# A change to a kernel

A Trainium2 kernel in raw Bass. Each change is traced through the code before it is run; then its result is given, and at the end why.

## The inputs

From the reference program:

~~~python
kernel_name = 'mk_seq_postln_d2_jaxref_r8_347a53'
~~~

The reference program's inputs, by name, type and shape:

~~~text
L0_attn_x: float32 [16, 256, 128]
L0_attn_ln1_g: float32 [128]
L0_attn_ln1_b: float32 [128]
L0_attn_w_qkv: float32 [128, 384]
L0_attn_b_qkv: float32 [384]
L0_attn_w_out: float32 [128, 128]
L0_attn_b_out: float32 [128]
L0_attn_ln2_g: float32 [128]
L0_attn_ln2_b: float32 [128]
L0_attn_w1: float32 [128, 512]
L0_attn_b1: float32 [512]
L0_attn_w2: float32 [512, 128]
L0_attn_b2: float32 [128]
L0_ffn_gate_weight: float32 [8, 128]
L0_ffn_w1: float32 [8, 512, 128]
L0_ffn_b1: float32 [8, 512]
L0_ffn_w2: float32 [8, 128, 512]
L0_ffn_b2: float32 [8, 128]
L1_attn_Wq: float32 [128, 128]
L1_attn_Wk: float32 [128, 128]
L1_attn_Wv: float32 [128, 128]
L1_attn_Wo: float32 [128, 128]
L1_attn_bo: float32 [128]
L1_ffn_gate_w: float32 [128, 8]
L1_ffn_w1: float32 [8, 128, 512]
L1_ffn_b1: float32 [8, 512]
L1_ffn_w2: float32 [8, 512, 128]
L1_ffn_b2: float32 [8, 128]
~~~

## The kernel

This version passes the check below. Parts that the changes do not touch are left out, as marked.

~~~python
import concourse.bass as bass
from concourse import mybir
from contextlib import ExitStack
P = 128
NB, TB, C = 16, 256, 128
T = NB * TB
NT = T // P
H, HD = 16, 8
BK = 64
E, F = 8, 512
FB = F // P
CT = 512
NC_ = T // CT
# ... lines 14 to 16 left out
ROW = C + 6
ROWS_OF = T
BLANKS = 9
NROWS = BLANKS * NC_ * 4 * P
BLANK = 131360.0
BLOCK = 2 * P
NBLK = (2 * T + E * (BLOCK - 1)) // BLOCK
WS = 64.0
# ... lines 25 to 37 left out
class Tally:
    def __init__(self, eng, sem, per, b):
        self.eng, self.sem, self.per, self.b, self.n = eng, sem, per, b, 0
    def inc(self, ins):
        ins.then_inc(self.sem, 1)
        self.n += 1
    def wait(self):
        self.eng.wait_ge(self.sem, self.b * self.per + self.n)
    def link(self, ins):
        self.inc(ins)
        self.wait()
class Turn:
    def __init__(self, i, off):
        self.n, self.p, self.half = i * 2 + off, off % 2, i + off // 2
        self.first = isinstance(i, int) and i * 2 + off < 1
        self.early = isinstance(i, int) and i * 2 + off < 2
def wait(eng, sem, value):
    if isinstance(value, int) and value <= 0:
        return
    eng.wait_ge(sem, value)
# ... lines 58 to 67 left out
    def sb(self, name, shape, dt=F32):
        return self.ctx.enter_context(self.nc.sbuf_tensor(f"{self.tag}__{name}", shape, dt))
    def ps(self, name, shape, dt=F32):
        return self.ctx.enter_context(self.nc.psum_tensor(f"{self.tag}__{name}", shape, dt))
    def sem(self, name):
        self.sems.append(self.nc.alloc_semaphore(f"{self.tag}__{name}"))
        return self.sems[-1]
PACKS = {
# ... lines 76 to 82 left out
    "d32": (F32, (("b1", ((E + 1) * FB,)), ("cols", (4,)), ("b2", (E,)), ("bitf", (15,)), ("bits", (45,)))),
# ... lines 84 to 103 left out
PARTS_0 = [
    [("scores", 2, 0), ("vproj", 2, 0), ("shift", 3, 1), ("lift", 1, 0), ("weights", 3, 0), ("values", 4, 3),
# ... lines 106 to 113 left out
def parts_0(step):
    for s in range(NB + STAGES_0 - 1):
        for part in PARTS_0:
            for what, stage, k in part:
                if what == "lift":
                    if s > 0:
# ... lines 120 to 126 stand in the diff
        wq, wk, wv, wo = f32["wq"], f32["wk"], f32["wv"], f32["wo"]
        cols = f32["cols"]
# ... lines 129 to 134 stand in the diff
        half = m.sb("half", [P, 2])
        rstd = m.sb("rstd", [P, 2])
        hn = m.sb("hn", [P, 2, C])
# ... lines 138 to 159 left out
        loaded = m.sem("loaded")
# ... lines 161 to 165 left out
        rstd_done = m.sem("rstd_done")
        pool_ln = m.sem("pool_ln")
        passed_pool, passed_dve = m.sem("passed_pool"), m.sem("passed_dve")
        hn_done = m.sem("hn_done")
# ... lines 170 to 196 left out
        def _(sp):
            sp.dma_start(x[:, 0:4, :], d["x"][:, 0:4, :]).then_inc(x_first, 16)
            for dst, src in ((a32[:], d["a32"]), (ident[:], d["ident"]), (a16[:], d["a16"]), (abf[:], d["abf"]),
                             (bo[:], d["b_out"].to_broadcast([P, C])), (bv[:], d["b_v"]),
                             (ks[0][:, :, 0:BK], d["kpad"]), (ks[1][:, :, 0:BK], d["kpad"]),
                             (ks[2][:, :, 0:BK], d["kpad"]),
# ... lines 203 to 208 stand in the diff
            for v in va:
                pool.memset(v[:], 0.0)
            pool.memset(hT[:, 0:BK], 0.0)
            pool.memset(mpad[:], 0.0).then_inc(cleared, 1)
            pool.wait_ge(cleared, 1)
# ... lines 214 to 219 stand in the diff
                    pool.wait_ge(var_done, n + 1)
                    settle(pool, passed_pool)
                    t = Tally(pool, pool_ln, 1, n)
                    t.link(pool.tensor_scalar(rstd[:], mv[:, :, 1], EPS, 1.0, ALU.add, ALU.mult))
                    pool.tensor_tensor(rstd[:], rstd[:], half[:], ALU.pow).then_inc(rstd_done, 1)
                if what == "norm":
                    rows_landed(pool, n)
                    for a in range(2):
                        ins = pool.tensor_tensor(keep["xs"][:, 2 * n + a, :], x[:, 2 * n + a, :], bo[:], ALU.add)
# ... lines 229 to 239 left out
        def _(act):
            act.wait_ge(loaded, 16 * LOADS)
            act.wait_ge(cleared, 4)
            def step(what, n, k):
                if what == "lift":
# ... lines 245 to 278 left out
        def _(dve):
            dve.wait_ge(loaded, 16 * LOADS)
            dve.wait_ge(cleared, 4)
            def step(what, n, k):
                if what == "stats":
                    rows_landed(dve, n)
                    wait(dve, rstd_done, n)
                    t = Tally(dve, ln, 3, n)
                    for a in range(2):
                        t.inc(dve.bn_stats(st[:, a, :], x[:, 2 * n + a, :]))
                    t.wait()
                    settle(dve, passed_dve)
                    t.inc(dve.bn_aggr(mv[:, 0, :], st[:, 0, :]))
                    dve.bn_aggr(mv[:, 1, :], st[:, 1, :]).then_inc(var_done, 1)
                if what == "norm":
                    wait(dve, lift_full, n)
                    dve.wait_ge(rstd_done, n + 1)
                    dve.tensor_scalar(hn[:, 0, :], x[:, 2 * n, :], mv[:, 0, 0:1], rstd[:, 0:1],
                                      ALU.subtract, ALU.mult)
                    dve.tensor_scalar(hn[:, 1, :], x[:, 2 * n + 1, :], mv[:, 1, 0:1], rstd[:, 1:2],
                                      ALU.subtract, ALU.mult).then_inc(hn_done, 1)
                if what == "low":
                    dve.wait_ge(high_done, n + 1)
                    for a in range(2):
                        ins = dve.scalar_tensor_tensor(out=low[:, a, :], in0=WA[:, a * TB:(a + 1) * TB],
                                                       scalar=cols[:, 2 + a:3 + a], in1=high[:, a, :],
                                                       op0=ALU.add, op1=ALU.subtract)
# ... lines 306 to 317 left out
                if what == "mpad":
# ... lines 319 to 323 left out
                    dve.tensor_tensor(mpad[:, k, :, :, 25], mx[:, k], mpad[:, k, :, :, 24],
                                      ALU.subtract).then_inc(mpad_done, 1)
                if what == "shift":
                    dve.wait_ge(mt_full, n * 2 + k + 1)
                    wait(dve, st_full, n * 8 - 4 + 4 * k)
                    dve.tensor_tensor(q2[:, k], qs[n % 2][:, :, k * P:(k + 1) * P], MT,
                                      ALU.subtract).then_inc(mt_free, 1)
                if what == "back":
# ... lines 332 to 337 left out
                    ins = dve.tensor_tensor(ob[n % 2][:, k, :].rearrange("p (a g e) -> p g a e", a=4, g=4),
                                            o4[:, :, :, 0:HD], rc4[:, :, :, None].to_broadcast([P, 4, 4, HD]),
                                            ALU.mult)
                    ins.then_inc(back_free, 1)
                if what == "output":
# ... lines 343 to 345 left out
                    x1, xs = keep["x1"][:, 2 * n:2 * n + 2, :], keep["xs"][:, 2 * n:2 * n + 2, :]
                    t.inc(dve.tensor_tensor(x1, WB[:, 0:TB].rearrange("p (t c) -> p t c", t=2), xs, ALU.add))
                    t.wait()
                    dve.tensor_tensor(xs, x1, x[:, 2 * n:2 * n + 2, :], ALU.add).then_inc(x1_done, 1)
            parts_0(step)
        @block.tensor
        def _(pe):
            pe.wait_ge(loaded, 16 * LOADS)
# ... lines 354 to 357 left out
            def step(what, n, k):
                if what == "lift":
                    wait(pe, lift_free, n)
                    wait(pe, proj_free, min(n * 4 - 1, NB * 4))
                    if n < NB:
                        pe.wait_ge(hn_done, n + 1)
                        for a in range(2):
                            ins = pe.transpose(WA[:, a * P:(a + 1) * P], hn[:, a, :], ident[:])
# ... lines 366 to 454 left out
M_JOBS = NC_
PAIRS_0 = NC_ * E
JOBS = M_JOBS + PAIRS_0
COUNT_0 = M_JOBS + 2
ROUNDS = 15
FOLD_0 = COUNT_0 + ROUNDS + 6
SPARE = 6
G_RING = 8
BEGIN, END = -4, JOBS + 3
def job(s):
    return ("m", s, 0) if s < M_JOBS else ("e", (s - M_JOBS) // E, (s - M_JOBS) % E)
def is_pair(s):
    return M_JOBS <= s < JOBS
# ... lines 468 to 475 stand in the diff
        out += [(s, s - 1)]
        if raw_pair(s) is not None:
            out += [(s, raw_pair(s))]
    return out
def places_0():
# ... lines 481 to 483 left out
    opens = {j for k, j in enumerate(order) if all(chunk(i) != chunk(j) for i in order[:k])}
    closes = {j: s for k, (s, j) in enumerate(folds_0()) if all(chunk(i) != chunk(j) for i in order[k + 1:])}
    ended = {s + 1: chunk(j) for j, s in closes.items()}
    return place, opens, set(closes), ended
def uses_0(ended):
    left, right = [], []
    for s in range(BEGIN, END):
        if 0 <= s - 1 < M_JOBS:
            left.append(("post", s - 1))
        if s in ended:
            left.append(("epost", ended[s]))
        if 0 <= s - 2 < M_JOBS:
            right.append(("turn", s - 2))
            left.append(("logits", s - 2))
        if 0 <= s + 3 < M_JOBS:
            right.append(("lift", s + 3))
        if 0 <= s - COUNT_0 <= ROUNDS + 1:
            left.append(("sum", s - COUNT_0))
        if s == COUNT_0 + ROUNDS + 2:
            left.append(("gates", 0))
    return {u: k for k, u in enumerate(left)}, {u: k for k, u in enumerate(right)}
def dense_0(nc, d, keep, gates, rows):
    with ExitStack() as ctx:
        m = Mem(nc, ctx, "d")
        d32, f32 = unpacked(m, "d32")
        b1, cols, b2, bitf = f32["b1"], f32["cols"], f32["b2"], f32["bitf"]
        bits = f32["bits"].bitcast(U32)
        xh, xl = m.sb("xh", [P, T], F16), m.sb("xl", [P, T], F16)
        w1h, w1l, w2h, w2l = (m.sb(n, [P, (E + 1) * FB * P], F16) for n in ("w1h", "w1l", "w2h", "w2l"))
        stage = m.sb("stage", [P, 2, 2, FB * P])
        hf = m.sb("hf", [P, 2, FB, CT])
# ... lines 515 to 521 stand in the diff
        st0 = m.sb("st0", [P, 4, 6])
        mv0 = m.sb("mv0", [P, 4, 2])
        rstd0 = m.sb("rstd0", [P, 4])
        st = m.sb("st", [P, 4, 6])
        mv = m.sb("mv", [P, 4, 2])
        rstd = m.sb("rstd", [P, 4])
        r = m.sb("r", [P, 4, C])
        hn = m.sb("hn", [P, 4, C])
        h2 = m.sb("h2", [P, CT])
# ... lines 531 to 538 stand in the diff
        below = m.sb("below", [P, 3, N])
        ones = m.sb("ones", [P, P])
        cnt = m.sb("cnt", [P, 3])
        neg = m.sb("neg", [P, 1])
# ... lines 543 to 548 left out
        add = m.sb("add", [P, 1], U32)
        kth = m.sb("kth", [P, 1])
        gt = m.sb("gt", [P, N])
        gT = m.sb("gT", [P, 2, P])
        HB = m.ps("HB", [P, 4, CT])
# ... lines 554 to 560 stand in the diff
        s_ = {n: m.sem(n) for n in names.split()}
        for p in range(2):
            s_["wl%d" % p] = m.sem("wl%d" % p)
        for p in range(G_RING):
            s_["g_in%d" % p] = m.sem("g_in%d" % p)
        place, opens, closes, ended = places_0()
        left, right = uses_0(ended)
        order = [j for _, j in folds_0()]
        xa, xs, x1, ident = keep["xa"], keep["xs"], keep["x1"], keep["ident"]
        def toks(c):
            return slice(c * CT, (c + 1) * CT)
# ... lines 572 to 576 left out
        def raw(s):
            i = s - M_JOBS
# ... lines 579 to 581 left out
            v = (x1 if i < NC_ else xs)[:, tiles(i % NC_), :]
            return v.rearrange("p a c -> p (a c)")
        def left_full(eng, *use):
            eng.wait_ge(s_["pb_full"], left[use] + 1)
        def right_full(eng, *use):
            eng.wait_ge(s_["qb_full"], right[use] + 1)
        block = ctx.enter_context(nc.Block())
        @block.sync
        def _(sp):
            sp.dma_start(d32[:], d["d32"]).then_inc(s_["loaded"], 16)
            for j in range(E + 1):
                wait(sp, s_["w_done"], j - 1)
# ... lines 594 to 604 stand in the diff
            sp.wait_ge(s_["sent"], 16)
            for k, j in enumerate(order):
                _, c, e = job(j)
# ... lines 608 to 617 stand in the diff
            for s in range(BEGIN, END):
                c = s + 2
                if 0 <= c < M_JOBS:
                    pool.wait_ge(s_["xh0_done"], c + 1)
                    pool.tensor_tensor(xl[:, toks(c)], h2[:], xh[:, toks(c)], ALU.subtract).then_inc(s_["xl0_done"], 1)
                if 0 <= s - 1 < M_JOBS or s in ended:
# ... lines 624 to 626 left out
                    t.link(pool.tensor_scalar(rstd[:], mv[:, :, 1], EPS, 1.0, ALU.add, ALU.mult))
                    pool.tensor_tensor(rstd[:], rstd[:], half[:], ALU.pow).then_inc(s_["rstd_done"], 1)
                    done += 1
                c = s + 4
                if 0 <= c < M_JOBS:
                    pool.wait_ge(s_["var0_done"], c + 1)
                    settle(pool, s_["passed_pool"])
                    t = Tally(pool, s_["pool0"], 1, c)
                    t.link(pool.tensor_scalar(rstd0[:], mv0[:, :, 1], EPS, 1.0, ALU.add, ALU.mult))
                    pool.tensor_tensor(rstd0[:], rstd0[:], half[:], ALU.pow).then_inc(s_["rstd0_done"], 1)
                c = s - 2
                if 0 <= c < M_JOBS:
                    pool.wait_ge(s_["xh1_done"], c + 1)
                    pool.tensor_tensor(xl[:, toks(c)], xT[:], xh[:, toks(c)], ALU.subtract).then_inc(s_["xl1_done"], 1)
        @block.scalar
        def _(act):
            act.wait_ge(s_["loaded"], 16)
            def hidden(j):
# ... lines 645 to 647 left out
                for f in range(FB):
# ... lines 649 to 651 left out
                    act.activation(hf[:, q, f], HB[:, f], gelu, scale=1.0 / WS,
# ... lines 653 to 658 left out
            def split(j):
                act.wait_ge(s_["wl%d" % (j % 2)], 32 * (j // 2 + 1))
                e = (j + E) % (E + 1)
                for a, w in enumerate((w1h, w2h)):
                    ins = act.activation(w[:, e * CT:(e + 1) * CT], stage[:, j % 2, a], ACT.Copy, scale=WS)
                ins.then_inc(s_["w_high"], 1)
            for s in range(BEGIN, END):
                c = s - 1
                if 0 <= c < M_JOBS:
                    act.wait_ge(s_["y_full"], c + 1)
                    wait(act, s_["pb_full"], left[("post", c - 2)] + 1 if c >= 2 else 0)
                    act.activation(accm[:, c % 2], YB[:, c % 2], ACT.Identity, scale=1.0 / WS,
                                   bias=cols[:, 2:3]).then_inc(s_["yf%d" % (c % 2)], 1)
                c = s + 2
                if 0 <= c < M_JOBS:
                    right_full(act, "lift", c)
                    wait(act, s_["xl0_done"], c)
                    act.activation(h2[:], QB[:], ACT.Identity, scale=cols[:, 0:1],
                                   bias=cols[:, 1:2]).then_inc(s_["qb_free"], 1)
                    act.wait_ge(s_["qb_free"], right[("lift", c)] + 1)
                    act.activation(xh[:, toks(c)], h2[:], ACT.Copy).then_inc(s_["xh0_done"], 1)
                if s == BEGIN:
# ... lines 681 to 684 left out
                if 0 <= c < M_JOBS:
                    right_full(act, "turn", c)
# ... lines 687 to 692 left out
                if 0 <= s - 4 < E:
                    split(s - 3)
        @block.vector
# ... lines 696 to 703 stand in the diff
            sums = Tally(dve, s_["fold_own"], 0, 0)
            def low(j, i):
                q, f = j % 2, slice(2 * i, 2 * i + 2)
                dve.wait_ge(s_["hi_done"], 2 * j + i + 1)
                wait(dve, s_["y_full"], j - 1)
                dve.tensor_tensor(hl[:, q, f], hf[:, q, f], hh[:, q, f], ALU.subtract).then_inc(s_["lo%d_done" % i], 1)
            def count(n):
# ... lines 711 to 713 left out
                ins.then_inc(s_["counted"], 1)
            def search(k):
                if k == 0:
                    own.wait()
                    dve.tensor_scalar(below[:, 0], L, 0.0, None, ALU.is_lt, ALU.add,
                                      accum_out=cnt[:, 0:1]).then_inc(s_["counted"], 1)
                    return
                left_full(dve, "sum", k - 1)
                if k == 1:
                    dve.tensor_scalar(neg[:], PB[:, 0:1], float(KEEP_FROM), None,
# ... lines 724 to 729 left out
                elif k <= ROUNDS + 1:
                    dve.tensor_scalar(fits[:], PB[:, 0:3], rank[:], None, ALU.is_le, ALU.add,
# ... lines 732 to 735 left out
                if k <= ROUNDS:
                    own.link(dve.tensor_tensor(cand[:], found[:].to_broadcast([P, 3]), bits[:, 3 * k - 3:3 * k],
                                               ALU.bitwise_or))
                    count(3)
                elif k == ROUNDS + 1:
                    own.link(dve.tensor_scalar(cand[:, 0:1], found[:], 1, None, ALU.bitwise_or))
                    count(1)
                else:
                    dve.tensor_scalar(add[:], PB[:, 0:1], rank[:], None, ALU.is_le).then_inc(s_["pb_free"], 1)
# ... lines 745 to 748 left out
                    dve.scalar_tensor_tensor(out=gt[:].rearrange("p (e t) -> p e t", e=E), in0=Let, scalar=kth[:],
                                             in1=Let, op0=ALU.is_ge, op1=ALU.mult).then_inc(s_["counted"], 1)
            def fold(j):
# ... lines 752 to 758 stand in the diff
                    dve.wait_ge(s_["y_full"], j + 1)
                    ins = dve.scalar_tensor_tensor(out=to, in0=YB[:, j % 2], scalar=b2s[:, e:e + 1],
                                                   in1=G[:, k % G_RING], op0=ALU.add, op1=ALU.mult)
# ... lines 762 to 764 left out
                    dve.wait_ge(s_["yf%d" % (j % 2)], j // 2 + 1)
                    dve.sem_inc(s_["g_used"], 1)
                else:
# ... lines 768 to 774 stand in the diff
                    else:
                        sums.link(ins)
            closed = 0
            for s in range(BEGIN, END):
                c = s - 3
                if 0 <= c < M_JOBS:
                    left_full(dve, "logits", c)
                    ins = dve.tensor_copy(keep["logits"][:, tiles(c), :],
                                          PB[:, 0:4 * E].rearrange("p (a e) -> p a e", a=4))
# ... lines 784 to 789 stand in the diff
                    search(s - COUNT_0)
                if s == COUNT_0 + ROUNDS + 3:
                    left_full(dve, "gates", 0)
                    dve.tensor_scalar(gT[:].rearrange("p a b -> p (a b)"), PB[:, 0:N], 1.0 / WS, None,
                                      ALU.mult).then_inc(s_["gt_done"], 1)
                    dve.sem_inc(s_["pb_free"], 1)
                if kept_raw(s - 1):
                    dve.wait_ge(s_["y_full"], s)
                    e = job(s - 1)[2]
                    dve.tensor_scalar(raw(s - 1), YB[:, (s - 1) % 2], b2s[:, e:e + 1], None,
                                      ALU.add).then_inc(s_["yf%d" % ((s - 1) % 2)], 1)
                elif is_pair(s - 1):
                    fold(s - 1)
                post = ("post", s - 1) if 0 <= s - 1 < M_JOBS else ("epost", ended[s]) if s in ended else None
                if post:
                    c = post[1]
                    left_full(dve, *post)
                    res = xs if post[0] == "post" else xa
                    dve.tensor_tensor(r[:], PB[:].rearrange("p (a c) -> p a c", a=4), res[:, tiles(c), :],
                                      ALU.add).then_inc(s_["pb_free"], 1)
                    dve.wait_ge(s_["pb_free"], left[post] + 1)
                    for a in range(4):
                        norms.inc(dve.bn_stats(st[:, a, :], r[:, a, :]))
                    norms.wait()
                    settle(dve, s_["passed_dve"])
                    for a in range(4):
                        ins = dve.bn_aggr(mv[:, a, :], st[:, a, :])
# ... lines 817 to 838 stand in the diff
                        first.inc(dve.bn_stats(st0[:, a, :], x1[:, 4 * c + a, :]))
                    first.wait()
                    settle(dve, s_["passed_dve"])
# ... lines 842 to 849 stand in the diff
                        cut = slice(e * CT, (e + 1) * CT)
# ... lines 851 to 856 stand in the diff
        def _(pe):
            def split_product(dst, wh, wl, vh, vl, begin, end):
                pe.matmul(dst, wh, vh, start=begin, stop=False)
                pe.matmul(dst, wh, vl, start=False, stop=False)
                return pe.matmul(dst, wl, vh, start=False, stop=end)
            def hidden(j):
                kind, c, e = job(j)
                pe.wait_ge(s_["xl0_done" if kind == "m" else "xl1_done"], c + 1)
                pe.wait_ge(s_["w_done"], 1 if kind == "m" else e + 2)
# ... lines 866 to 882 left out
            def turned(bank, full, of):
                for a in range(4):
                    ins = pe.transpose(bank[:, a * P:(a + 1) * P], of(a), ident[:])
                ins.then_inc(s_[full], 1)
            for s in range(BEGIN, END):
# ... lines 888 to 890 left out
                if 0 <= c < M_JOBS:
                    wait(pe, s_["pb_free"], left[("post", c)])
                    pe.wait_ge(s_["yf%d" % (c % 2)], c // 2 + 1)
                    turned(PB, "pb_full", lambda a: accm[:, c % 2, a * P:(a + 1) * P])
                if s in ended:
# ... lines 896 to 902 stand in the diff
                    pe.wait_ge(s_["xn_done"], c + 1)
                    turned(QB, "qb_full", lambda a: xa[:, 4 * c + a, :])
                if 0 <= s < JOBS:
                    down(s)
                if 0 <= c < M_JOBS:
                    wait(pe, s_["pb_free"], left[("logits", c)])
                    pe.wait_ge(s_["qb_free"], right[("turn", c)] + 1)
                    for a in range(4):
                        ins = pe.matmul(PB[:, a * E:(a + 1) * E], xT[:, a * P:(a + 1) * P], keep["gate0"][:],
                                        start=True, stop=True)
                    ins.then_inc(s_["pb_full"], 1)
                c = s + 3
                if 0 <= c < M_JOBS:
                    wait(pe, s_["qb_free"], right[("lift", c)])
                    pe.wait_ge(s_["hn_done"], c + 1)
                    turned(QB, "qb_full", lambda a: hn[:, a, :])
                k = s - COUNT_0
                if 0 <= k <= ROUNDS + 1:
                    n = 3 if 0 < k <= ROUNDS else 1
                    pe.wait_ge(s_["pb_free"], left[("sum", k)])
                    pe.wait_ge(s_["counted"], k + 1)
                    pe.matmul(PB[:, 0:n], ones[:], cnt[:, 0:n], start=True, stop=True).then_inc(s_["pb_full"], 1)
                if k == ROUNDS + 2:
                    pe.wait_ge(s_["pb_free"], left[("gates", 0)])
                    pe.wait_ge(s_["counted"], k + 1)
                    for a in range(2):
                        ins = pe.transpose(PB[:, a * P:(a + 1) * P], gt[:, a * P:(a + 1) * P], ident[:])
                    ins.then_inc(s_["pb_full"], 1)
PARTS_1 = [
# ... lines 932 to 934 left out
    [("values", 3), ("linear", 3), ("keys", 1), ("queries", 1), ("lift", 0), ("copy", 3), ("join", 0), ("rank", 5),
     ("rows", 5), ("slots", 6), ("send0", 6), ("send1", 7), ("split", 1)]]
# ... lines 937 to 940 left out
def parts_1(step):
    by_step = {"lift": (0, NB - 1), "lower": (4, NB + 4), "join": (4, NB + 5)}
# ... lines 943 to 953 left out
def blocks_1(nc, m, d, keep, rows, parts, out, banks, att):
    SS, BA, BB, BC, BD = banks
    c32, f32 = unpacked(m, "c32")
    estart, before, steps, number, lane = (f32[n] for n in ("estart", "before", "steps", "number", "lane"))
    xa, base, G, ident, ident16 = keep["xa"], keep["base"], keep["G"], keep["ident"], keep["ident16"]
    w1h, w1l, w2h, w2l = (keep[n] for n in ("w1h", "w1l", "w2h", "w2l"))
    b1 = m.sb("b1", [P, E * FB])
    b2 = m.sb("b2", [P, 4 * C])
# ... lines 962 to 971 left out
    first = m.sb("first", [P, NBLK])
# ... lines 973 to 977 left out
    words = [m.sb(f"xin{p}", [P, 2, ROW]) for p in range(XIN)]
# ... lines 979 to 983 left out
    which = m.sb("which", [P, 2, 2])
# ... lines 985 to 989 left out
    NG = NT // 4
# ... lines 991 to 993 left out
    mv = [m.sb(f"mv{q}", [P, 4, 2]) for q in range(NG)]
    rstd = [m.sb(f"rstd{q}", [P, 4]) for q in range(NG)]
# ... lines 996 to 1002 left out
    names = ("loaded half_set tab_own table_done tp_full xt_done h_full gelu_done high_own lo_done y_full ys_done "
             "dest_own dest_done gt_full gt_done sum_full st_own var_done "
             "ln_own rstd_done shift_done xo_done stored passed_pool passed_dve act_out dve_out")
# ... lines 1006 to 1018 left out
    loads = [(c32[:], d["c32"]), (b1[:], d["e1_b1"]), (b2[:], d["e1_b2"])]
    def early(sp):
        for dst, src in loads:
            sp.dma_start(dst, src).then_inc(s["loaded"], 16)
    def sync(sp):
        sp.wait_ge(s["table_done"], 1)
        for b in range(NBLK):
            wait(sp, s["tp_full"], b - XIN + 1)
            wait(sp, s["dest_done"], b - XIN + 1)
            at = sp.value_load(row_at[0:1, b:b + 1], min_val=0, max_val=NROWS - BLOCK)
            if b == 0:
                for p in range(SENT):
                    sp.wait_ge(att["sent%d" % p], NB // 2 // SENT * 128)
            sp.dma_start(words[b % XIN][:], rows[ds(at, BLOCK), :].rearrange("(a p) c -> p a c", p=P)
                         ).then_inc(s["landed%d" % (b % XIN)], 16)
        fetch(sp, 0)
        for q in range(NG):
            sp.wait_ge(s["xo_done"], q + 1)
            sp.dma_start(out[:, 4 * q:4 * q + 4, :], xo[q][:]).then_inc(s["stored"], 16)
        sp.wait_ge(s["stored"], 16 * NG)
    def normal(pool, q):
# ... lines 1040 to 1042 left out
        c.link(pool.tensor_scalar(rstd[q][:], mv[q][:, :, 1], EPS, 1.0, ALU.add, ALU.mult))
        pool.tensor_tensor(rstd[q][:], rstd[q][:], half[:], ALU.pow).then_inc(s["rstd_done"], 1)
    def gpsimd(pool):
        pool.memset(half[:], -0.5).then_inc(s["half_set"], 1)
        pool.wait_ge(s["half_set"], 1)
# ... lines 1048 to 1056 left out
    def scalar(act):
        def turned(b):
            act.wait_ge(s["tp_full"], b + 1)
            wait(act, s["h_full"], 2 * b - 4)
            act.activation(xt[b % 3][:], TP[b % 2], ACT.Copy).then_inc(s["xt_done"], 1)
# ... lines 1062 to 1079 left out
        act.wait_ge(s["loaded"], 16 * len(loads))
# ... lines 1081 to 1099 left out
    def moved(dve, q):
        dve.wait_ge(s["rstd_done"], q + 1)
        dve.scalar_tensor_tensor(out=shift[q][:], in0=mv[q][:, :, 0], scalar=-1.0, in1=rstd[q][:],
                                 op0=ALU.mult, op1=ALU.mult).then_inc(s["shift_done"], 1)
    def vector(dve):
        settle(dve, s["dve_out"])
        dve.wait_ge(s["loaded"], 16 * len(loads))
# ... lines 1107 to 1144 left out
        def halves(b):
            p = b % 2
            for i in range(2):
# ... lines 1148 to 1152 left out
                dve.tensor_tensor(hl[p][:, f], hf[p][:, f], hh[p][:, f], ALU.subtract).then_inc(s["lo_done"], 1)
# ... lines 1154 to 1161 left out
        for q in range(NG):
# ... lines 1163 to 1168 left out
            for a in range(4):
                ins = dve.bn_aggr(mv[q][:, a, :], st[q % 2][:, a, :])
                ins.then_inc(s["var_done"], 1) if a == 3 else c.inc(ins)
# ... lines 1172 to 1174 left out
    def tensor(pe):
        at = {}
        def turned(b):
            pe.wait_ge(s["landed%d" % (b % XIN)], 16 * (b // XIN + 1))
            wait(pe, s["xt_done"], b - 1)
            for i in range(2):
                for a in range(2):
                    ins = pe.transpose(TP[b % 2][:, i, a * P:(a + 1) * P], xin[b % XIN][:, a, i * C:(i + 1) * C],
                                       ident16[:])
            ins.then_inc(s["tp_full"], 1)
# ... lines 1185 to 1226 left out
        pe.wait_ge(s["loaded"], 16 * len(loads))
# ... lines 1228 to 1243 left out
def attention_1(nc, d, keep, rows, parts, out, w1, w2):
    with ExitStack() as ctx:
# ... lines 1246 to 1249 left out
        same_head, before, gate1 = f32["same_head"][0:GW], f32["before"], f32["gate1"]
        ident16, identb, causal, causalT = f16["ident16"], bf16["identb"], bf16["causal"], bf16["causalT"]
        ident, xa = keep["ident"], keep["xa"]
# ... lines 1253 to 1282 left out
        mv = m.sb("mv", [P, 2, 2])
        rstd = m.sb("rstd", [P, 2])
# ... lines 1285 to 1333 left out
        def ready(eng):
            eng.wait_ge(s["loaded"], 16 * len(loads))
# ... lines 1336 to 1338 left out
        def _(sp):
            for dst, src in loads:
                sp.dma_start(dst, src).then_inc(s["loaded"], 16)
            early(sp)
            def step(what, n):
                if what == "fetch":
                    wait(sp, s["split_low"], n - 1)
# ... lines 1346 to 1351 left out
        def _(pool):
# ... lines 1353 to 1366 left out
            def step(what, n):
# ... lines 1368 to 1378 left out
                if what == "rows":
# ... lines 1380 to 1382 left out
                    pool.tensor_tensor(x[:, a:a + 2, C:2 * C], xa[:, 2 * n:2 * n + 2, :], x[:, a:a + 2, 0:C],
                                       ALU.subtract).then_inc(s["rows_done"], 1)
# ... lines 1385 to 1394 left out
                if what == "join" and n < NB + 4:
# ... lines 1396 to 1400 left out
                    pool.tensor_tensor(rstd[:], rstd[:], half[:], ALU.pow).then_inc(s["rstd_done"], 1)
# ... lines 1402 to 1411 left out
        def _(act):
            ready(act)
            def step(what, n):
# ... lines 1415 to 1449 left out
                if what == "rows":
                    act.wait_ge(s["xn_done"], n + 1)
# ... lines 1452 to 1462 left out
                if what == "split":
                    act.wait_ge(s["landed%d" % (n % 2)], 32 * (n // 2 + 1))
                    act.activation(stage[:, n % 2], stage[:, n % 2], ACT.Copy, scale=WS).then_inc(s["scaled"], 1)
# ... lines 1466 to 1475 left out
        def _(dve):
            ready(dve)
            def step(what, n):
# ... lines 1479 to 1485 left out
                if what == "features":
# ... lines 1487 to 1490 left out
                    for a, bank in enumerate((BC, BD)):
# ... lines 1492 to 1495 left out
                        dve.tensor_tensor(qd[:, a].rearrange("p (h e) -> p h e", e=HD), q,
                                          qm[:, a, :, None].to_broadcast([P, GH, HD]),
                                          ALU.subtract).then_inc(s["qd_done"], 1)
# ... lines 1499 to 1510 left out
                if what == "max":
# ... lines 1512 to 1518 left out
                    dve.tensor_tensor(mpad[:, :, :, 25], mx[:], mpad[:, :, :, 24],
                                      ALU.subtract).then_inc(s["mpad_done"], 1)
                if what == "shift":
                    dve.wait_ge(s["mt_full"], n + 1)
                    wait(dve, s["st_full"], n)
                    dve.tensor_tensor(q2[:], qs[n % 2][:].rearrange("p (k q) -> p k q", k=2), MT,
                                      ALU.subtract).then_inc(s["q2_done"], 1)
# ... lines 1526 to 1550 left out
                if what == "join":
# ... lines 1552 to 1566 left out
                    if n < NB + 4:
# ... lines 1568 to 1573 left out
                        dve.bn_aggr(mv[:, 1, :], st[:, 1, :]).then_inc(s["var_done"], 1)
                if what == "norm":
                    dve.wait_ge(s["rstd_done"], n + 1)
# ... lines 1577 to 1579 left out
                    ins.then_inc(s["xn_done"], 1)
                if what == "rank":
                    c = Tally(dve, s["lg_own"], 7, n)
                    c.link(dve.tensor_reduce(lm[:], lg[:], AX.X, ALU.max))
                    dve.tensor_tensor(ld[:], lg[:], lm[:, :, None].to_broadcast([P, 4, E]),
                                      ALU.subtract).then_inc(s["ld_done"], 1)
# ... lines 1586 to 1616 left out
                if what == "slots":
                    c = Tally(dve, s["sc_own"], 3, n)
                    c.n = 1
                    c.link(dve.tensor_tensor(sof[:], own_k[:], sc[:, None].to_broadcast([P, 2, 4, E]), ALU.mult))
# ... lines 1621 to 1626 left out
        def _(pe):
            ready(pe)
            def step(what, n):
                if what == "lift":
# ... lines 1631 to 1633 left out
                    for a in range(2):
                        ins = pe.transpose(BA[:, a * P:(a + 1) * P], xa[:, 2 * n + a, :], ident[:])
# ... lines 1636 to 1658 left out
                if what == "scores":
# ... lines 1660 to 1663 left out
                    for g in range(LH):
                        rows = slice(32 * g, 32 * g + 32)
                        pe.matmul(SS[:, g, 0:2 * P], qs[n % 2][rows, P:2 * P], ks[n % 3][rows, :],
                                  start=True, stop=False, skip_group_check=True)
                        pe.matmul(SS[:, g, 2 * P:3 * P], qs[n % 2][rows, 0:P], ks[n % 3][rows, 0:P],
# ... lines 1669 to 1680 left out
                if what == "weights":
# ... lines 1682 to 1686 left out
                    for g in range(LH):
                        rows = slice(32 * g, 32 * g + 32)
                        for i, (w, k) in enumerate(((0, 1), (1, 1), (0, 0))):
                            pe.matmul(SS[:, g, i * P:(i + 1) * P], ks[n % 3][rows, w * P:(w + 1) * P], q2[rows, k],
# ... lines 1691 to 1719 left out
                if what == "lower":
# ... lines 1721 to 1727 left out
                    if n >= 5:
                        pe.wait_ge(s["xn_done"], n - 4)
                        for a in range(2):
                            ins = pe.transpose(BA[:, TB + a * P:TB + (a + 1) * P], xa[:, 2 * (n - 5) + a, :], ident[:])
                    ins.then_inc(s["lower_full"], 1)
                if what == "join":
# ... lines 1734 to 1741 left out
                    if n >= 7 and n % 2:
# ... lines 1743 to 1746 left out
                        for a in range(4):
                            ins = pe.matmul(BB[:, at + (a + 1) * E:at + 5 * E].rearrange("p (a e) -> p a e", e=E), ones[:],
                                            chosen[:, a:a + 1].to_broadcast([P, 4 - a, E]), start=False,
# ... lines 1750 to 1757 left out
def program(nc, d, out):
    gates0 = nc.dram_tensor("gates0", [E, T], F32, kind="Internal").ap()
    rows = nc.dram_tensor("rows", [NROWS, ROW], F32, kind="Internal").ap()
    parts = nc.dram_tensor("parts", [2 * T, C], F32, kind="Internal").ap()
    with ExitStack() as ctx:
        m = Mem(nc, ctx, "keep")
        keep = {"ident": m.sb("ident", [P, P]), "gate0": m.sb("gate0", [P, E]),
                "xa": m.sb("xa", [P, NT, C]), "logits": m.sb("logits", [P, NT, E])}
# ... lines 1766 to 1772 stand in the diff
            for n in ("w1h", "w1l", "w2h", "w2l"):
                keep[n] = m2.sb(n, [P, E * FB * P], F16)
            keep["base"], keep["G"] = m2.sb("base", [P, E]), m2.sb("G", [P, NT, E])
            attention_1(nc, d, keep, rows, parts, out, d["e1_w1"], d["e1_w2"])
def heads_to_rows(w, rows, copies=(0, 1, 2)):
    import numpy as np
    lead = w.shape[:-1]
    out = np.zeros(lead + (rows, 4, 32), w.dtype)
    v = w.reshape(lead + (rows, 4, HD))
    for r in copies:
        out[..., HD * r:HD * r + HD] = v
    return out.reshape(lead + (rows, P))
# ... lines 1785 to 1830 left out
def layout(a):
# ... lines 1832 to 1856 left out
    own = {"b1": np.concatenate([per_row(a["L0_ffn_b1"]), per_row(a["L0_attn_b1"])], 1), "cols": mc,
           "b2": np.ascontiguousarray(a["L0_ffn_b2"].T), "bitf": c["bitf"], "bits": c["bits"]}
# ... lines 1859 to 1879 left out
    b2 = np.zeros((4, E, 4, C), np.float32)
    for t in range(4):
        b2[t, :, t] = a["L1_ffn_b2"]
    out["e1_b2"] = np.tile(b2.reshape(4 * E, 4 * C), (4, 1))
# ... lines 1884 to 1900 left out
~~~

## The check

Each version is built for the chip and then run in the instruction-level simulator with its race detector on. The run must end, and the outputs must be finite and agree with the reference within bounds. A version can fail by a data race, a semaphore race, a deadlock, NaN or inf, wrong values, a read of memory that it has not written, or a refusal by the build. The simulator fills memory that was never written with NaN and refuses most reads of bytes that still belong to an earlier tile. The race detector takes semaphore waits and drains, with what follows from them, as order. Queue order serves between TensorE's matmuls and transposes, except in the row-tile case below; on another engine it does not order a compute instruction's write after an earlier compute instruction's read, whatever the distance. It also counts as data races, when nothing orders them, two engines on one PSUM bank and 32-partition quadrant, reads included; two matmuls from different row tiles of one tiling mode into one bank and quadrant; and two Pool instructions in which different Q7 cores both read or both write the same 16 partitions, the cores being counted from each operand's start partition. A wait on an engine's compute instruction covers its earlier compute instructions. Most reads of SBUF or PSUM bytes last written under another tensor's name are refused, padding included.

## Change 1, to the kernel above

~~~diff
--- before.py
+++ after.py
@@ -120,7 +120,7 @@
                         step(what, s - 1, k)
                 elif 0 <= s - stage < NB:
                     step(what, s - stage, k)
-def attention_0(nc, d, keep):
+def attention_0(nc, d, keep, rows):
     with ExitStack() as ctx:
         m = Mem(nc, ctx, "a")
         (a32, f32), (a16, f16), (abf, bf16) = (unpacked(m, n) for n in ("a32", "a16", "abf"))
@@ -129,6 +129,9 @@
         spread = f16["spread"]
         ident, ident16, identb, causal = keep["ident"], f16["ident16"], bf16["identb"], bf16["causal"]
         bo = m.sb("bo", [P, P])
+        blank = m.sb("blank", [P, 4, ROW])
+        blanks = rows.rearrange("(i p r) c -> p i r c", p=P, r=4)
+        blank_set, blanked = m.sem("blank_set"), m.sem("blanked")
         x = m.sb("x", [P, NT, C])
         st = m.sb("st", [P, 2, 6])
         mv = m.sb("mv", [P, 2, 2])
@@ -203,6 +206,12 @@
                              (keep["gate0"][:], d["gate0"])):
                 sp.dma_start(dst, src).then_inc(loaded, 16)
             sp.dma_start(x[:, 4:NT, :], d["x"][:, 4:NT, :]).then_inc(x_rest, 16)
+            sp.wait_ge(blank_set, 1)
+            for i in range(BLANKS * NC_):
+                if i >= 8:
+                    sp.wait_ge(blanked, 16 * (i - 7))
+                sp.dma_start(blanks[:, i], blank[:]).then_inc(blanked, 16)
+            sp.wait_ge(blanked, 16 * BLANKS * NC_)
         @block.gpsimd
         def _(pool):
             pool.memset(half[:], -0.5)
@@ -214,6 +223,7 @@
             for v in va:
                 pool.memset(v[:, :, :, HD:HD + 1], 1.0).then_inc(cleared, 1)
             pool.wait_ge(cleared, 4)
+            pool.memset(blank[:], BLANK).then_inc(blank_set, 1)
             pool.wait_ge(loaded, 16 * LOADS)
             def step(what, n, k):
                 if what == "stats":
@@ -468,8 +478,10 @@
 def kept_raw(s):
     return is_pair(s) and s + 1 < FOLD_0
 def raw_pair(s):
-    i = s - FOLD_0
-    return M_JOBS + i if i >= 0 and kept_raw(M_JOBS + i) else None
+    for j in range(M_JOBS, FOLD_0):
+        if kept_raw(j) and FOLD_0 + (j - M_JOBS) * 9 // 5 == s:
+            return j
+    return None
 def folds_0():
     out = []
     for s in range(FOLD_0, JOBS + 1):
@@ -515,7 +527,7 @@
         hh = m.sb("hh", [P, 2, FB, CT], F16)
         hl = m.sb("hl", [P, 2, FB, CT], F16)
         accm = m.sb("accm", [P, 2, CT])
-        acc = m.sb("acc", [P, 4, CT])
+        acc = m.sb("acc", [P, NC_, CT])
         tmp = m.sb("tmp", [P, CT])
         b2s = m.sb("b2s", [P, E])
         half = m.sb("half", [P, 4])
@@ -531,8 +543,6 @@
         xT = m.sb("xT", [P, CT])
         spare = m.sb("spare", [P, SPARE, CT])
         G = m.sb("G", [P, G_RING, CT])
-        blank = m.sb("blank", [P, 1, ROW])
-        blanks = rows.rearrange("(i p r) c -> p i r c", p=P, r=4)
         N = NT * E
         L = keep["logits"][:].rearrange("p a e -> p (a e)")
         Ls = m.sb("Ls", [P, N])
@@ -554,7 +564,7 @@
         YB = m.ps("YB", [P, 2, CT])
         PB = m.ps("PB", [P, CT])
         QB = m.ps("QB", [P, CT])
-        names = ("loaded half_set blank_set blanked w_high w_done var0_done rstd0_done hn_done lift_done xl0_done "
+        names = ("loaded half_set w_high w_done var0_done rstd0_done hn_done lift_done xl0_done "
                  "ln0 ln1 pool0 pool1 passed_pool passed_dve h_full h_free hi_done lo0_done lo1_done y_full yf0 yf1 macc_done "
                  "pb_full pb_free qb_full qb_free xh0_done xT_done xh1_done xl1_done var_done rstd_done xn_done "
                  "own counted raw_done gt_done sent g_used acc_done fold_own b2_done")
@@ -594,11 +604,6 @@
                 for a, n in enumerate(("w1", "w2")):
                     src = d["m_" + n] if j == 0 else d["e0_" + n][:, (j - 1) * CT:j * CT]
                     sp.dma_start(stage[:, j % 2, a], src).then_inc(s_["wl%d" % (j % 2)], 16)
-            sp.wait_ge(s_["blank_set"], 1)
-            for i in range(BLANKS * NC_):
-                if i % 4 == 0:
-                    sp.wait_ge(s_["counted"], min(i // 4 + 1, ROUNDS + 2))
-                sp.dma_start(blanks[:, i], blank[:].to_broadcast([P, 4, ROW])).then_inc(s_["blanked"], 16)
             sp.wait_ge(s_["gt_done"], 1)
             cells = gates.rearrange("e (t j) -> (e t) j", j=P).rearrange("(a p) j -> p a j", p=P)
             sp.dma_start(cells, gT[:]).then_inc(s_["sent"], 16)
@@ -608,10 +613,8 @@
                 wait(sp, s_["g_used"], k - G_RING + 1)
                 sp.dma_start(G[:, k % G_RING], gates[e:e + 1, toks(c)].to_broadcast([P, CT])
                              ).then_inc(s_["g_in%d" % (k % G_RING)], 16)
-            sp.wait_ge(s_["blanked"], 16 * BLANKS * NC_)
         @block.gpsimd
         def _(pool):
-            pool.memset(blank[:], BLANK).then_inc(s_["blank_set"], 1)
             pool.memset(half[:], -0.5).then_inc(s_["half_set"], 1)
             pool.wait_ge(s_["half_set"], 1)
             done = 0
@@ -696,8 +699,6 @@
         def _(dve):
             dve.memset(ones[:], 1.0)
             dve.memset(found[:], 0)
-            dve.wait_ge(s_["loaded"], 16)
-            dve.tensor_scalar(b2s[:], b2, WS, None, ALU.mult).then_inc(s_["b2_done"], 1)
             own = Tally(dve, s_["own"], 0, 0)
             norms = Tally(dve, s_["ln1"], 0, 0)
             first = Tally(dve, s_["ln0"], 0, 0)
@@ -752,7 +753,7 @@
                 _, c, e = job(j)
                 k = place[j]
                 dve.wait_ge(s_["g_in%d" % (k % G_RING)], 16 * (k // G_RING + 1))
-                to = acc[:, c % 4] if j in opens else tmp[:]
+                to = acc[:, c] if j in opens else tmp[:]
                 if kept_raw(j):
                     ins = dve.tensor_tensor(to, raw(j), G[:, k % G_RING], ALU.mult)
                 else:
@@ -768,7 +769,7 @@
                     ins.then_inc(s_["g_used"], 1)
                     dve.wait_ge(s_["g_used"], k + 1)
                 if j not in opens:
-                    ins = dve.tensor_tensor(acc[:, c % 4], acc[:, c % 4], tmp[:], ALU.add)
+                    ins = dve.tensor_tensor(acc[:, c], acc[:, c], tmp[:], ALU.add)
                     if j in closes:
                         ins.then_inc(s_["acc_done"], 1)
                         dve.wait_ge(s_["acc_done"], [i for i in order if i in closes].index(j) + 1)
@@ -784,6 +785,15 @@
                     ins.then_inc(s_["pb_free"], 1)
                     if c == M_JOBS - 1:
                         dve.wait_ge(s_["pb_free"], left[("logits", c)] + 1)
+                c = s + 3
+                if 0 <= c < M_JOBS:
+                    if c:
+                        right_full(dve, "lift", c - 1)
+                    dve.wait_ge(s_["rstd0_done"], c + 1)
+                    for a in range(4):
+                        ins = dve.tensor_scalar(hn[:, a, :], x1[:, 4 * c + a, :], mv0[:, a, 0:1], rstd0[:, a:a + 1],
+                                                ALU.subtract, ALU.mult)
+                        ins.then_inc(s_["hn_done"], 1) if a == 3 else first.inc(ins)
                 if 0 <= s < JOBS:
                     low(s, 1)
                 if 0 <= s - COUNT_0 <= ROUNDS + 2:
@@ -817,22 +827,6 @@
                         ins.then_inc(s_["var_done"], 1) if a == 3 else norms.inc(ins)
                 if 0 <= s + 1 < JOBS:
                     low(s + 1, 0)
-                if post:
-                    closed += 1
-                    dve.wait_ge(s_["rstd_done"], closed)
-                    for a in range(4):
-                        ins = dve.tensor_scalar(xa[:, 4 * c + a, :], r[:, a, :], mv[:, a, 0:1], rstd[:, a:a + 1],
-                                                ALU.subtract, ALU.mult)
-                        ins.then_inc(s_["xn_done"], 1) if a == 3 else norms.inc(ins)
-                c = s + 3
-                if 0 <= c < M_JOBS:
-                    if c:
-                        right_full(dve, "lift", c - 1)
-                    dve.wait_ge(s_["rstd0_done"], c + 1)
-                    for a in range(4):
-                        ins = dve.tensor_scalar(hn[:, a, :], x1[:, 4 * c + a, :], mv0[:, a, 0:1], rstd0[:, a:a + 1],
-                                                ALU.subtract, ALU.mult)
-                        ins.then_inc(s_["hn_done"], 1) if a == 3 else first.inc(ins)
                 c = s + 4
                 if 0 <= c < M_JOBS:
                     for a in range(4):
@@ -842,8 +836,16 @@
                     for a in range(4):
                         ins = dve.bn_aggr(mv0[:, a, :], st0[:, a, :])
                         ins.then_inc(s_["var0_done"], 1) if a == 3 else first.inc(ins)
-                if s == BEGIN or 0 <= s - 5 < E:
-                    j = 0 if s == BEGIN else s - 4
+                if post:
+                    c = post[1]
+                    closed += 1
+                    dve.wait_ge(s_["rstd_done"], closed)
+                    for a in range(4):
+                        ins = dve.tensor_scalar(xa[:, 4 * c + a, :], r[:, a, :], mv[:, a, 0:1], rstd[:, a:a + 1],
+                                                ALU.subtract, ALU.mult)
+                        ins.then_inc(s_["xn_done"], 1) if a == 3 else norms.inc(ins)
+                if s == BEGIN + 1 or 0 <= s - 5 < E:
+                    j = 0 if s == BEGIN + 1 else s - 4
                     e = (j + E) % (E + 1)
                     dve.wait_ge(s_["w_high"], j + 1)
                     for a, (high, lo) in enumerate(((w1h, w1l), (w2h, w2l))):
@@ -851,6 +853,9 @@
                         ins = dve.scalar_tensor_tensor(out=lo[:, cut], in0=stage[:, j % 2, a], scalar=WS,
                                                        in1=high[:, cut], op0=ALU.mult, op1=ALU.subtract)
                     ins.then_inc(s_["w_done"], 1)
+                    if j == 0:
+                        dve.wait_ge(s_["loaded"], 16)
+                        dve.tensor_scalar(b2s[:], b2, WS, None, ALU.mult).then_inc(s_["b2_done"], 1)
                 if raw_pair(s) is not None:
                     fold(raw_pair(s))
         @block.tensor
@@ -896,7 +901,7 @@
                     e = ended[s]
                     pe.wait_ge(s_["pb_free"], left[("epost", e)])
                     pe.wait_ge(s_["acc_done"], sorted(ended).index(s) + 1)
-                    turned(PB, "pb_full", lambda a: acc[:, e % 4, a * P:(a + 1) * P])
+                    turned(PB, "pb_full", lambda a: acc[:, e, a * P:(a + 1) * P])
                 c = s - 2
                 if 0 <= c < M_JOBS:
                     wait(pe, s_["qb_free"], right[("turn", c)])
@@ -1766,7 +1771,7 @@
         with ExitStack() as c1:
             m1 = Mem(nc, c1, "dense")
             keep["x1"], keep["xs"] = m1.sb("x1", [P, NT, C]), m1.sb("xs", [P, NT, C])
-            attention_0(nc, d, keep)
+            attention_0(nc, d, keep, rows)
             dense_0(nc, d, keep, gates0, rows)
         with ExitStack() as c2:
             m2 = Mem(nc, c2, "routed")
~~~

### Trace

1. Hunks, in diff order.
 - `attention_0` takes `rows`. It adds `blank` [P,4,ROW], a DRAM view `blanks`, and semaphores `blank_set` and `blanked`.
 - SP in attention: 72 blank stores, with a wait inside the loop and one at the end. Pool: a memset of `blank`.
 - `raw_pair` spreads the raw folds by 9/5. `acc` goes from 4 to NC_=8 slots, also in the fold and in PE's `turned`.
 - In dense, `blank`, its semaphores and stores are removed.
 - DVE in dense: `b2s` is set after the first weight split; `hn` moves before `low(s, 1)`; `xn` moves after the var0 block; the first split moves to BEGIN+1.

2. Space in dense, bytes per partition.
 - keep 17952; `x1` and `xs` 32768; `d32` 432; `xh`, `xl` 16384; w1/w2 36864; stage 8192; `hf`, `hh`, `hl` 32768; `accm` 4096; `acc` 16384; `tmp` 2048; `b2s` and `half` 48; statistics 288; `r`, `hn`, `h2`, `xT` 8192; `spare` 12288; `G` 16384.
 - `Ls` 1024, `below` 3072, `ones` 512, `cnt`, `neg`, `add`, `kth` 24, `gt` and `gT` 2048.
 - The sum is 211768 against about 208 KiB, so about 1,000 to 1,200 are free. Lines 543 to 548 are left out; the uses seen there (`found`, `cand`, `fits`, `rank`) are a few words each. No overflow is shown.

3. The blank memset: `pool.memset(blank[:], BLANK).then_inc(blank_set, 1)`, then `sp.wait_ge(blank_set, 1)` before the first store. Bytes and name agree. The view has 9*8*4*128 rows, so i runs 0..71, and `blanks[:, i]` is [P,4,ROW] like the source. The 72 targets are disjoint.

4. The loop on SP: does each wait name one set of increments? Stores 0 to 7 go out with no wait, each with `.then_inc(blanked, 16)`. At i=8 the line is `sp.wait_ge(blanked, 16 * (i - 7))`, value 16, with eight stores outstanding on that one semaphore. At i=40 the value is 528, with 40 stores issued for a total of 640. At i=71 it is 1024 with 1136 issued.

5. Could order on the SP queue make value 16 mean store 0? The Trainium skill's DMA page says that completion is not FIFO per issuing engine and that a shared semaphore can be filled by a later DMA's engine completions; it asks for one semaphore per in-flight slot. So the 16 at i=8 can come from store 3, or from parts of several. Increments 1 to 7 are not ordered with that wait. Only the last wait, 16*72, takes the total. No data depends on the throttle, as the source is constant, but the wait itself can be met by different increments. Printed rings of the base use one semaphore per slot (`g_in%d`, `landed%d`), and `loaded` waits for its total. This is a semaphore race on the printed lines.

6. `raw_pair`: FOLD_0 = 10+15+6 = 31; kept jobs are 8..29. Job 8 folds at 31, job 18 at 31+18=49, job 29 at 31+37=68. Offsets strictly increase, so one raw fold at most per s. Storage is 16 slots in `x1`/`xs` plus 6 spare = 22 = the kept count.

7. Chunk ends: chunk 0 closes at 43, 1 at 58, 2 at 68, 3 at 40, 4 at 48, 5 at 56, 6 at 64, 7 at 72. The keys of `ended` are 44, 59, 69, 41, 49, 57, 65, 73, all distinct and below END=75. Eight `acc` slots hold all live chunks. `fold` runs in the order of `folds_0`: at 31, job 30 and then job 8. PE's `sorted(ended).index(s) + 1` agrees with the closing order.

8. `hn` moved up: at s it needs `rstd0_done` for c=s+3, which Pool gives at s-1 from var0 of DVE's s-1. It needs lift c-1, which PE does at s-1. Neither needs `low(s, 1)`. `mv0` is rewritten after `first.wait()`, on later bn_stats, so the reads in `hn` are covered. No cycle appears in the printed waits.

9. `xn` moved down: which wait orders its reads of `r` before the next write of `r`? Before, `first.wait()` in the var0 block came after `xn`. Now it comes before. At s=1, `xn` for c=0 reads `r`; at s=2, post 1 writes `r[:]` on the same engine.
 - For s=3: PE's `wait(pe, s_["pb_free"], left[("post", c)])` is 3, which includes the logits copy at DVE's s=3, later than `xn` of s=2; `left_full` carries that back. Covered.
 - For s=2: `left[("post", 1)]` is 1, met by post 0's own write of `r`, before `xn`. `right_full` for lift 4 and `rstd0_done` 6 both come from work issued before `xn` of s=1. PE's `xn_done` wait for turn 0 stands after post 1 in PE's s=2. `low(2, 1)` waits on `hi_done` and `y_full`, which need DVE work from before `xn` of s=1 only.
 So on the printed lines this write follows an earlier DVE read with queue order alone: a second fault, a data race.

10. The `b2s` move: `dve.wait_ge(s_["loaded"], 16)` moves with the write, at BEGIN+1=-3. Folds start at 31 and raw reads at s=9, with many DVE waits between. `w_done` 1 now comes at s=-3, and `hidden("m")` waits for it. The old SP waits on `counted` are gone, and SP then waits only for `gt_done`, incremented at s=28.

11. Weighing: two faults stand. The partial waits on `blanked` happen in `attention_0`, at the ninth store, well before dense; they are a race by count on every schedule. The lost wait for `r` comes later, at dense s=2. The forecast is that the semaphore race is reported first, with the data race on `r` as the alternative.

Verdict before the run: it fails with a semaphore race (chance of passing: 12 in 100).

### Result

The version failed with a semaphore race.

~~~text
SemaphoreRace: SP (I-74) waits for semaphore $101 a__blanked >= 16, which can be met by SP (I-65) (incremented it to 16) and also by SP (I-72) (incremented it to 128): on hardware the wait may pass after either.
~~~

## Trying a fix

Steps 4 and 5 found it: I-74's wait for 16 on `a__blanked` can be met after I-65 or after I-72, which brought it to 128. Each of eight slots gets its own semaphore. Step 9's unordered rewrite of `r` is mended too, by a wait on `xn_done`.

~~~diff
--- before.py
+++ after.py
@@ -132,5 +132,5 @@
         blank = m.sb("blank", [P, 4, ROW])
         blanks = rows.rearrange("(i p r) c -> p i r c", p=P, r=4)
-        blank_set, blanked = m.sem("blank_set"), m.sem("blanked")
+        blank_set, blanked = m.sem("blank_set"), [m.sem(f"blanked{p}") for p in range(8)]
         x = m.sb("x", [P, NT, C])
         st = m.sb("st", [P, 2, 6])
@@ -209,8 +209,8 @@
             sp.wait_ge(blank_set, 1)
             for i in range(BLANKS * NC_):
-                if i >= 8:
-                    sp.wait_ge(blanked, 16 * (i - 7))
-                sp.dma_start(blanks[:, i], blank[:]).then_inc(blanked, 16)
-            sp.wait_ge(blanked, 16 * BLANKS * NC_)
+                wait(sp, blanked[i % 8], 16 * (i // 8))
+                sp.dma_start(blanks[:, i], blank[:]).then_inc(blanked[i % 8], 16)
+            for p in range(8):
+                sp.wait_ge(blanked[p], 2 * BLANKS * NC_)
         @block.gpsimd
         def _(pool):
@@ -815,4 +815,5 @@
                     c = post[1]
                     left_full(dve, *post)
+                    wait(dve, s_["xn_done"], closed)
                     res = xs if post[0] == "post" else xa
                     dve.tensor_tensor(r[:], PB[:].rearrange("p (a c) -> p a c", a=4), res[:, tiles(c), :],
~~~

Each semaphore now has one store in flight: store i waits for 16 * (i // 8), and the final waits take 144, the nine stores of a slot. Before each write of `r`, `closed` equals the `xn` blocks already issued, so that wait cannot deadlock. Seven more semaphores should fit, though the total is not printed. The left-out lines remain the main risk beside a hidden further race. Chance of passing: 82 in 100.

The patched version passed the check.

The run confirms that the patched version builds and passes the check; it was not run on a chip. Eight semaphores, each with one store in flight, cure the semaphore race and keep the limit of eight stores. A store now waits for its own slot's predecessor. The wait on `xn_done` was not tested alone, so neither the race on `r` nor the need for that wait is proven. Dropping the inner wait would also end the race, at the cost of the throttle.

## Why change 1 failed

The rule comes from the message and the Trainium skill's DMA page: a partial count on a semaphore shared by DMAs in flight does not name the one that landed. The end wait took the whole total and was sound. Before the change the stores were paced by `counted`, which DVE raises in its own order, and `blanked` was waited on for its total alone.

On a chip the early pass would only let more stores into flight. The 72 targets are disjoint, the printed lines write `blank` once, and the final wait covers all stores. Only the checker objects (no chip run).

The trace in hindsight. Steps 4 and 5 decided it and hold. The space sum of 211768 bytes, the fold ends 43, 58 and 68 and the wait values 528 and 1024 all recount.

Step 9's second fault, the rewrite of `r` at s=2, was not reported, since the run stopped earlier; it was never run alone and stays likely. The patched version does not have it: the wait on `xn_done` stands before the write, with `closed` 1 at s=2. Step 2 leaves lines 543 to 548 unseen, and step 9 leans on unprinted lines such as 888 to 890 adding no order; the passing build settles that space suffices.

To carry over. When a loop of DMAs on one semaphore is throttled, check whether each wait asks for everything issued so far, or whether each increment that it leaves out is ordered after the ones that it counts; where neither holds, a partial count can be met by any store in flight, so pace by an ordered engine's counter or one semaphore per slot.
